# A change to a kernel

A Trainium2 kernel in Tile for eight cores. Each change is traced through the code before it is run; then its result is given, and at the end why.

## The reference

~~~python
import numpy as np
import jax
import jax.numpy as jnp
def _softmax(x, axis=-1):
    return jax.nn.softmax(x, axis=axis)
def _gelu(x):
    return jax.nn.gelu(x, approximate=True)
def _silu(x):
    return jax.nn.silu(x)
def _sigmoid(x):
    return jax.nn.sigmoid(x)
def _layernorm(x, axis=-1, eps=1e-05):
    m = jnp.mean(x, axis=axis, keepdims=True)
    v = jnp.var(x, axis=axis, keepdims=True)
    return (x - m) / jnp.sqrt(v + eps)
def _scatter_add(tgt, idx, src, axis=0):
    return tgt.at[idx].add(src)
def _segment_sum(src, seg, n):
    return jax.ops.segment_sum(src, seg, n)
kernel_name = 'mk_adaln_d1_jaxref_r8_361d2b'
def setup_float32(seed: int=0):
    np.random.seed(seed)
    _w = jnp.asarray
    def _L0_attn_setup():
        import jax, jax.numpy as jnp
        import numpy as np
        import math
        B, T, E = (2, 256, 256)
        G, QPG, D = (4, 4, 128)
        def sinusoidal_pe(t, d, dtype):
            pos = jnp.arange(t, dtype=jnp.float32)[:, None]
            i = jnp.arange(0, d, 2, dtype=jnp.float32)
            inv_freq = jnp.exp(-(jnp.log(10000.0) * i / d))
            ang = pos * inv_freq
            pe = jnp.zeros((t, d), dtype=jnp.float32)
            pe = pe.at[:, 0::2].set(jnp.sin(ang)).at[:, 1::2].set(jnp.cos(ang))
            return pe.astype(dtype)
        key = jax.random.key(0)
        ks = jax.random.split(key, 6)
        s = lambda fan_in: 1.0 / math.sqrt(fan_in)
        return {'x': jax.random.normal(ks[0], (B, T, E), dtype=jnp.float32), 'wq': jax.random.uniform(ks[1], (E, G * QPG * D), jnp.float32, -s(E), s(E)), 'bq': jax.random.uniform(ks[2], (G * QPG * D,), jnp.float32, -s(E), s(E)), 'wkv': jax.random.uniform(ks[3], (E, 2 * G * D), jnp.float32, -s(E), s(E)), 'bkv': jax.random.uniform(ks[4], (2 * G * D,), jnp.float32, -s(E), s(E)), 'wo': jax.random.uniform(ks[5], (G * QPG * D, E), jnp.float32, -s(G * QPG * D), s(G * QPG * D))}
    _L0_attn_in = _L0_attn_setup()
    def _L0_ffn_setup():
        import jax, jax.numpy as jnp
        import numpy as np
        NUM_EXPERTS_PER_TOK = 2
        key = jax.random.key(0)
        k1, k2, k3, k4 = jax.random.split(key, 4)
        B, S, D, O, E = (4, 256, 256, 256, 8)
        x = jax.random.normal(k1, (B, S, D), dtype=jnp.float32)
        gate_w = jax.random.normal(k2, (E, D), dtype=jnp.float32) * (1.0 / np.sqrt(D))
        expert_w = jax.random.normal(k3, (E, O, D), dtype=jnp.float32) * (1.0 / np.sqrt(D))
        expert_b = jax.random.normal(k4, (E, O), dtype=jnp.float32) * 0.01
        return {'x': x, 'gate_w': gate_w, 'expert_w': expert_w, 'expert_b': expert_b}
    _L0_ffn_in = _L0_ffn_setup()
    _L0_c = _w((lambda *s: np.random.randn(*s).astype(np.float32) * 0.05)(2, 256))
    _L0_wmod = _w((lambda *s: np.random.randn(*s).astype(np.float32) * 0.05)(256, 6 * 256) * 256 ** (-0.5))
    _d = {'L0_attn_x': _L0_attn_in['x'], 'L0_attn_wq': _L0_attn_in['wq'], 'L0_attn_bq': _L0_attn_in['bq'], 'L0_attn_wkv': _L0_attn_in['wkv'], 'L0_attn_bkv': _L0_attn_in['bkv'], 'L0_attn_wo': _L0_attn_in['wo'], 'L0_ffn_gate_w': _L0_ffn_in['gate_w'], 'L0_ffn_expert_w': _L0_ffn_in['expert_w'], 'L0_ffn_expert_b': _L0_ffn_in['expert_b'], 'L0_c': _L0_c, 'L0_wmod': _L0_wmod}
    _x0 = _d['L0_attn_x']
    _d['L0_attn_x'] = jax.random.normal(jax.random.fold_in(jax.random.key(0), 1), (2, 1024, 256), dtype=_x0.dtype)
    del _x0
    return _d
def reference_float32(L0_attn_x, L0_attn_wq, L0_attn_bq, L0_attn_wkv, L0_attn_bkv, L0_attn_wo, L0_ffn_gate_w, L0_ffn_expert_w, L0_ffn_expert_b, L0_c, L0_wmod):
    def _L0_attn_ref(x, wq, bq, wkv, bkv, wo):
        import jax, jax.numpy as jnp
        import numpy as np
        import math
        B, T, E = (2, 256, 256)
        G, QPG, D = (4, 4, 128)
        def sinusoidal_pe(t, d, dtype):
            pos = jnp.arange(t, dtype=jnp.float32)[:, None]
            i = jnp.arange(0, d, 2, dtype=jnp.float32)
            inv_freq = jnp.exp(-(jnp.log(10000.0) * i / d))
            ang = pos * inv_freq
            pe = jnp.zeros((t, d), dtype=jnp.float32)
            pe = pe.at[:, 0::2].set(jnp.sin(ang)).at[:, 1::2].set(jnp.cos(ang))
            return pe.astype(dtype)
        b, t, e = x.shape
        q = (x @ wq + bq).reshape(b, t, G, QPG, D).transpose(0, 2, 3, 1, 4)
        kv = (x @ wkv + bkv).reshape(b, t, G, 1, 2 * D).transpose(0, 2, 3, 1, 4)
        k, v = (kv[..., :D], kv[..., D:])
        pe = sinusoidal_pe(t, D, x.dtype)
        q = q + pe
        k = k + pe
        scores = jnp.einsum('bgqtd,bgksd->bgqts', q, k) / math.sqrt(D)
        causal = jnp.tril(jnp.ones((t, t), dtype=bool))
        scores = jnp.where(causal, scores, -jnp.inf)
        probs = jax.nn.softmax(scores, axis=-1)
        out = jnp.einsum('bgqts,bgksd->btgqd', probs, v).reshape(b, t, G * QPG * D)
        return out @ wo
    def _L0_ffn_ref(x, gate_w, expert_w, expert_b):
        import jax, jax.numpy as jnp
        import numpy as np
        NUM_EXPERTS_PER_TOK = 2
        B, S, D = x.shape
        xf = x.reshape(B * S, D)
        gate_logits = xf @ gate_w.T
        top_vals, top_idx = jax.lax.top_k(gate_logits, NUM_EXPERTS_PER_TOK)
        w = jax.nn.softmax(top_vals.astype(jnp.float32), axis=-1).astype(x.dtype)
        y_all = jnp.einsum('td,eod->teo', xf, expert_w) + expert_b[None, :, :]
        y_sel = jnp.take_along_axis(y_all, top_idx[:, :, None], axis=1)
        out = jnp.sum(y_sel * w[:, :, None], axis=1)
        return out.reshape(B, S, -1)
    x = L0_attn_x
    mod = (_silu(L0_c) @ L0_wmod).reshape(L0_c.shape[0], 6, 1, -1)
    sa, ca, ga, sb, cb, gb = (mod[:, 0], mod[:, 1], mod[:, 2], mod[:, 3], mod[:, 4], mod[:, 5])
    ga = (2 * (ga >= 0) - 1) * jnp.maximum(jnp.abs(ga), 0.25)
    gb = (2 * (gb >= 0) - 1) * jnp.maximum(jnp.abs(gb), 0.25)
    h = _layernorm(x, axis=-1) * (1 + ca) + sa
    x = x + ga * _L0_attn_ref(h, L0_attn_wq, L0_attn_bq, L0_attn_wkv, L0_attn_bkv, L0_attn_wo)
    h = _layernorm(x, axis=-1) * (1 + cb) + sb
    x = x + gb * _L0_ffn_ref(h, L0_ffn_gate_w, L0_ffn_expert_w, L0_ffn_expert_b)
    return x
_drawn_inputs = setup_float32
def setup_float32(seed=0):
    import zlib
    import numpy as np
    out = dict(_drawn_inputs(seed))
    spreads = {}
    factors = {'L0_attn_wq': 6.173,
     'L0_attn_bq': 8.0,
     'L0_attn_wkv': 3.393,
     'L0_attn_bkv': 5.693,
     'L0_attn_wo': 3.031,
     'L0_ffn_expert_b': 38.134}
    for name, (base, spread) in spreads.items():
        noise = np.random.default_rng([zlib.crc32(name.encode()), seed]).standard_normal(out[name].shape)
        drawn = base * np.exp(spread * noise) if base else spread * noise
        out[name] = jnp.asarray(drawn.astype(out[name].dtype))
    for name, factor in factors.items():
        out[name] = (out[name] * factor).astype(out[name].dtype)
    return out
def setup_inputs():
    return {k: jnp.asarray(v).astype(jnp.bfloat16) for k, v in setup_float32(0).items()}
def reference(**inputs):
    out = reference_float32(**{k: v.astype(jnp.float32) for k, v in inputs.items()})
    return jax.tree.map(lambda v: v.astype(jnp.bfloat16), out)
~~~

## The kernel

This version passes the check below. Parts that the changes do not touch are left out, as marked.

~~~python
import ml_dtypes
import numpy as np
import concourse.bass as bass
from concourse import mybir
BF = mybir.dt.bfloat16
F32 = mybir.dt.float32
ALU = mybir.AluOpType
ACT = mybir.ActivationFunctionType
T = 1024
E = 256
D = 128
NH = 4
SCALE = float(1.0 / np.sqrt(128.0))
EPS = 1e-5
RL_MIN = 1e-30
RL_MAX = 1e30
def input_shard_spec():
    grp = ("core_b", "hbm")
    return {
        "L0_attn_x": ("core_a", None, None),
        "L0_attn_wq": (None, grp),
        "L0_attn_bq": (grp,),
        "L0_attn_wkv": (None, grp),
        "L0_attn_bkv": (grp,),
        "L0_attn_wo": (grp, None),
        "L0_ffn_expert_w": (("core_a", "core_b", "hbm"), None, None),
    }
def _bf(a):
    return np.ascontiguousarray(a, dtype=np.float32).astype(ml_dtypes.bfloat16)
def _pe_t():
    pos = np.arange(T, dtype=np.float32)[:, None]
    i = np.arange(0, D, 2, dtype=np.float32)
    inv_freq = np.exp(-(np.log(np.float32(10000.0)) * i / np.float32(D))).astype(np.float32)
    ang = pos * inv_freq
    pe = np.zeros((T, D), dtype=np.float32)
    pe[:, 0::2] = np.sin(ang)
    pe[:, 1::2] = np.cos(ang)
    return _bf(pe.T)
def _sel():
    s = np.zeros((5, 128, 128), dtype=np.float32)
    for q in range(128):
        s[4, q, (q % 8) * 16 + q // 8] = 1.0
    for t in range(4):
        for k in range(128):
            b, i = k // 64, k % 16
            s[t, k, b * 64 + t * 16 + i] = 1.0
    return _bf(s.transpose(1, 0, 2))
def kernel(tc, ins, outs):
# ... lines 49 to 65 left out
    ):
        V, S, P, G = nc.vector, nc.scalar, nc.tensor, nc.gpsimd
        x_sb = cp.tile([128, 8, E], BF, name="x_sb")
        x_res = cp.tile([128, 8, E], BF, name="x_res")
        c3 = cp.tile([3, E], BF, name="c3")
        wmod_sb = cp.tile([128, 2, 6 * E], BF, name="wmod_sb")
        wkv_sb = cp.tile([128, 2, 256], BF, name="wkv_sb")
        wq_sb = cp.tile([128, 2, 512], BF, name="wq_sb")
        peT = cp.tile([128, T], BF, name="peT")
        b6 = cp.tile([6, D], BF, name="b6")
        ew_sb = cp.tile([128, 2, E], BF, name="ew_sb")
        wo_sb = cp.tile([128, NH, E], BF, name="wo_sb")
        gw_sb = cp.tile([8, E], BF, name="gw_sb")
        eb_sb = cp.tile([16, E], BF, name="eb_sb")
        sel = cp.tile([128, 5, 128], BF, name="sel")
        ident = cp.tile([128, 128], BF, name="ident")
        ones_bf = cp.tile([128, 128], BF, name="ones_bf")
        eps_t = cp.tile([128, 1], F32, name="eps_t")
        warm = cp.tile([128, 512], BF, name="warm")
        s6 = cp.tile([128, 2, 8], BF, name="s6")
        sg = cp.tile([128, 2, 4], F32, name="sg")
        modT = cp.tile([128, 16, 4], F32, name="modT")
        ca1 = cp.tile([128, 2], F32, name="ca1")
        gT = cp.tile([128, 2, 2, 4], F32, name="gT")
        gc1 = cp.tile([128, 2, 2, 4], F32, name="gc1")
        gc2 = cp.tile([128, 2, 2, 4], F32, name="gc2")
        hT = [cp.tile([128, T], BF, name=f"hT{k}") for k in range(2)]
        mv = cp.tile([128, 8, 2], F32, name="mv")
        rstd = cp.tile([128, 8], F32, name="rstd")
        xn = cp.tile([128, 8, E], BF, name="xn")
        bT = cp.tile([128, 8], F32, name="bT")
        KT = cp.tile([128, T], BF, name="KT")
        QT = cp.tile([128, NH, T], BF, name="QT")
        rla = cp.tile([128, 8, NH], F32, name="rla")
        Va = cp.tile([128, 8, 130], BF, name="Va")
        wo_ga = cp.tile([128, NH, E], BF, name="wo_ga")
        gaR = cp.tile([128, E], BF, name="gaR")
        gwT = cp.tile([128, 2, 8], BF, name="gwT")
        bmask = cp.tile([128, 2], F32, name="bmask")
        sb2 = cp.tile([128, 2, 2], BF, name="sb2")
        sbe = cp.tile([2, E], BF, name="sbe")
        sbG = cp.tile([2, 8, E], BF, name="sbG")
        sbr = cp.tile([16, E], BF, name="sbr")
        sgR = cp.tile([128, 8], F32, name="sgR")
        selm = cp.tile([128, 4, 128], BF, name="selm")
        qident = cp.tile([128, 128], BF, name="qident")
        sbW = cp.tile([16, E], BF, name="sbW")
        gbR = cp.tile([128, E], F32, name="gbR")
        cbR = cp.tile([128, E], F32, name="cbR")
        sbR = cp.tile([128, E], F32, name="sbR")
        WeT = cp.tile([128, 8, 2, E], BF, name="WeT")
        ewT = cp.tile([128, 2, E], BF, name="ewT")
        PIECES = ((0, 4, E), (4, 3, E + 2), (7, 1, E + 4))
        pay = [cp.tile([128, n * w], BF, name=f"pay{q}") for q, n, w in PIECES]
        rcv = [cp.tile([128, n * w], BF, name=f"rcv{q}") for q, n, w in PIECES]
        fin = [cp.tile([128, 8, E], BF, name=f"fin{p}") for p in range(2)]
        mine = [cp.tile([128, E], BF, name=f"mine{p}") for p in range(2)]
        rcv_s = [cp.tile([128, 4 * E], BF, name=f"rcv_s{p}") for p in range(2)]
        fin_s = [cp.tile([128, 8, E], BF, name=f"fin_s{p}") for p in range(2)]
        mine_s = [cp.tile([128, E], BF, name=f"mine_s{p}") for p in range(2)]
# ... lines 126 to 131 left out
        ) as cc, tc.manual_schedule():
            def all_gather(dst, src, sem):
                inc = cc.remote_dma_broadcast_einops(dst, src, remote_sem=sem, repeat="R p f -> S p R f")
                cc.wait_inc(sem, inc, acquire=[dst])
            def all_to_all(dst, src, sem):
                inc = cc.remote_dma_broadcast_einops(dst, src, remote_sem=sem, rearrange="R (S i) f -> S (R i) f")
                cc.wait_inc(sem, inc, acquire=[dst])
# ... lines 139 to 173 left out
            def warm_up(n, pool=psM, tag="m"):
                pw = pool.tile([128, 512], F32, tag=tag, name="ps_warm")
                for _ in range(n):
                    P.matmul(pw[:], lhsT=warm[:, 0:128], rhs=warm[:], start=True, stop=True)
            def mod_matmuls(lo, hi, pool=psM, tag="m"):
                psm = pool.tile([128, 512], F32, tag=tag, name="ps_mod")
# ... lines 180 to 189 left out
                hi_t = cp.tile([128, 8, 4], F32, name=f"modhi{lo}")
                V.tensor_copy(hi_t[:, 0 : hi - lo, 0:3], v[:, :, 0:3])
                return v, hi_t
            def mod_finish(lo, hi, v, hi_t):
                V.tensor_tensor(modT[:, lo:hi, 0:3], hi_t[:, 0 : hi - lo, 0:3], v[:, :, 3:6], ALU.add)
            reps = {}
            def rep_of(name, src, own=False):
                reps[name] = []
                for k in range(2):
                    t = cp.tile([128, 128], BF, name=f"rep_{name}{k}")
                    if own:
                        G.tensor_copy(t[:], src[:, k, 0:1].broadcast_to([128, 128]))
                    else:
                        G.tensor_copy(
                            t[:].rearrange("p (b m) -> p b m", b=2),
                            src[:, k, 1:3].unsqueeze(2).broadcast_to([128, 2, 64]),
                        )
                    reps[name].append(t)
            def row_of(name):
                psr = psM.tile([128, 512], F32, tag="m", name="ps_row")
                for k in range(2):
                    P.matmul(
                        psr[:, k * 128 : (k + 1) * 128], lhsT=reps[name][k][:], rhs=ident[:], start=True, stop=True
                    )
                return psr[:, 0:E]
            def stats(ns):
                sts = []
                for n in ns:
                    st = wp.tile([128, 6], F32, tag="st", bufs=4, name="st")
                    V.bn_stats(st[:], x_sb[:, n, :])
                    sts.append(st)
                for n, st in zip(ns, sts):
                    V.bn_aggr(mv[:, n, :], st[:])
            def rstd_of(dst, var):
                t1 = wp.tile([128, 8], F32, tag="lnv", name="lnv")
                n = dst.shape[1]
                S.activation(t1[:, 0:n], var, ACT.Ln, bias=eps_t[:])
                S.activation(dst, t1[:, 0:n], ACT.Exp, scale=-0.5)
            def normalise(n, eng=V):
                eng.tensor_scalar(
                    xn[:, n, :], x_sb[:, n, :], mv[:, n, 0:1], rstd[:, n : n + 1], ALU.subtract, ALU.mult
                )
            pst = {}
            def ln_transposes(n, w, pool=psM, tags=("m", "m")):
                if n % w == 0:
                    for k in range(2):
                        pst[k] = pool.tile([128, w * 128], BF, tag=tags[k], name=f"ps_t{k}")
                c = (n % w) * 128
                for k in range(2):
                    P.transpose(pst[k][:, c : c + 128], xn[:, n, k * 128 : (k + 1) * 128], ident[:])
            def hT_evac(cs, both=False):
                V.tensor_scalar(hT[0][:, cs], pst[0][:], ca1[:, 0:1], modT[:, 0, 0:1], ALU.mult, ALU.add)
                if both:
                    V.tensor_scalar(hT[1][:, cs], pst[1][:], ca1[:, 1:2], modT[:, 1, 0:1], ALU.mult, ALU.add)
                else:
                    S.activation(hT[1][:, cs], pst[1][:], ACT.Identity, bias=modT[:, 1, 0:1], scale=ca1[:, 1:2])
            def proj(cs, w, dst, bias, eng, pool, tag):
                n = cs.stop - cs.start
                ps = pool.tile([128, 512], F32, tag=tag, name="ps_qk")
# ... lines 249 to 257 left out
                else:
                    t = wp.tile([128, 512], BF, tag="qb", bufs=3, name="qb")
                    S.activation(t[:], ps[:], ACT.Identity, bias=bias)
                    V.tensor_tensor(dst, t[:], peT[:, cs], ALU.add)
            def k_proj(cs, eng, pool=psM, tag="m"):
                proj(cs, wkv_sb[:, :, 0:128], KT[:, cs], bT[:, 4:5], eng, pool, tag)
            def q_proj(cs, h, eng, pool=psS, tag="S"):
                proj(cs, wq_sb[:, :, h * 128 : (h + 1) * 128], QT[:, h, cs], bT[:, h : h + 1], eng, pool, tag)
            def v_proj(n0, n1, eng, pool=psM, tag="m"):
                psv = pool.tile([128, n1 - n0, 128], F32, tag=tag, name="ps_v")
                for n in range(n0, n1):
                    for k in range(2):
                        P.matmul(
                            psv[:, n - n0, :], lhsT=hT[k][:, n * 128 : (n + 1) * 128], rhs=wkv_sb[:, k, 128:256],
                            start=(k == 0), stop=(k == 1),
                        )
                if eng == "dve":
                    V.tensor_copy(Va[:, n0:n1, 0:128], psv[:])
                else:
                    S.copy(Va[:, n0:n1, 0:128], psv[:])
            pts = {}
            acc_o = {}
            LAST_BANK = ((0, 0), (0, 1), (1, 0), (0, 2))
            def s_unit(qt, kb):
                pss = psS.tile([128, 512], F32, tag="S", name="ps_s")
# ... lines 283 to 286 left out
                pt = pp.tile([128, 512], BF, tag="P", name="pt")
# ... lines 288 to 295 left out
            def pv_unit(qt, kb, first, last):
                if first:
                    acc_o[0] = psO.tile([128, 512], F32, tag="oA", name="ps_oA")
                    acc_o[1] = psO.tile([128, 512], F32, tag="oB", name="ps_oB")
                pt = pts.pop((qt, kb))
                for h in range(NH):
                    i, c = LAST_BANK[h] if qt == 7 else (h // 2, h % 2)
                    P.matmul(
                        acc_o[i][:, c * 129 : c * 129 + 129],
# ... lines 305 to 311 left out
            def o_evac(qt):
                at, rls, ovs = [], [], []
                for i in range(2):
                    ov = acc_o[i][:, 0:258].rearrange("p (h c) -> p h c", h=2)
                    rl = rla[:, qt, 2 * i : 2 * i + 2]
                    V.reciprocal(rl, ov[:, :, 128])
                    rls.append(rl)
                    ovs.append(ov)
                for i in range(2):
                    t = wp.tile([128, 2, 128], BF, tag=f"at{i}", name="at")
                    if i == 1:
                        for h in range(2):
                            S.mul(t[:, h, :], ovs[i][:, h, 0:128], rls[i][:, h : h + 1])
                    else:
                        V.tensor_tensor(
                            t[:], ovs[i][:, :, 0:128], rls[i].unsqueeze(2).broadcast_to([128, 2, 128]), ALU.mult
                        )
                    at.append(t)
                at_of[qt] = at
            def o_transposes(qt):
                at = at_of.pop(qt)
                aT = [wp.tile([128, 2, 128], BF, tag=f"aT{i}", bufs=4, name="aT") for i in range(2)]
                psa = psM.tile([128, NH, 128], BF, tag="m", name="ps_at")
                for h in range(NH):
                    P.transpose(psa[:, h, :], at[h // 2][:, h % 2, :], sel[:, 4, :])
                for i in range(2):
                    V.tensor_scalar(aT[i][:], psa[:, 2 * i : 2 * i + 2, :], bT[:, 5:6], None, ALU.add)
                aT_of[qt] = aT
            def last_evac():
                ovs = [acc_o[0][:, 0:387].rearrange("p (h c) -> p h c", h=3), acc_o[1][:, 0:129]]
                rl = rla[:, 7, :]
                V.reciprocal(rl[:, 0:3], ovs[0][:, :, 128])
                V.reciprocal(rl[:, 3:4], ovs[1][:, 128:129])
                at01 = cp.tile([128, 2, 128], BF, name="at01")
                at2 = cp.tile([128, 128], BF, name="at2")
                at3 = cp.tile([128, 128], BF, name="at3")
# ... lines 348 to 350 left out
                S.mul(at2[:], ovs[1][:, 0:128], rl[:, 3:4])
                V.tensor_scalar(at3[:], ovs[0][:, 2, 0:128], rl[:, 2:3], None, ALU.mult)
                return at01, at2, at3
            def last_transposes(at01, at2, at3):
                aT01 = cp.tile([128, 2, 128], BF, name="aT01")
                aT2 = cp.tile([128, 128], BF, name="aT2")
                aT3 = cp.tile([128, 128], BF, name="aT3")
                pa = psM.tile([128, 2, 128], BF, tag="m", name="ps_a01")
                pb = psS.tile([128, 128], BF, tag="S", name="ps_a2")
                pc = psM.tile([128, 128], BF, tag="m", name="ps_a3")
# ... lines 361 to 363 left out
                P.transpose(pc[:], at3[:], sel[:, 4, :])
                V.tensor_scalar(aT01[:], pa[:], bT[:, 5:6], None, ALU.add)
                S.activation(aT2[:], pb[:], ACT.Identity, bias=bT[:, 5:6])
                V.tensor_scalar(aT3[:], pc[:], bT[:, 5:6], None, ALU.add)
                return aT01[:, 0, :], aT01[:, 1, :], aT2[:], aT3[:]
            def last_proj(aT):
                hf = E // 2
                ps = [psO.tile([128, 512], F32, tag="oAoB"[2 * i : 2 * i + 2], name="ps_lp") for i in range(2)]
# ... lines 372 to 378 left out
                V.scalar_tensor_tensor(
                    pay[2][:, 0:hf], x_res[:, 7, 0:hf], 0.25, ps[0][:, 0:hf], ALU.mult, ALU.add,
                    accum_out=pay[2][:, E : E + 1],
                )
                with nc.allow_low_precision(reason="the row sums travel as bf16, like the rows"):
                    S.activation(
                        pay[2][:, hf:E], ps[1][:, 0:hf], ACT.Identity, accum_out=pay[2][:, E + 1 : E + 2]
                    )
            def out_proj(qt):
                aT = aT_of.pop(qt)
                piece = 0 if qt < 4 else 1
                q0, _, w = PIECES[piece]
                c = (qt - q0) * w
                psp = psM.tile([128, 512], F32, tag="m", name="ps_p")
# ... lines 393 to 397 left out
                V.scalar_tensor_tensor(
                    pay[piece][:, c : c + E], x_res[:, qt, :], 0.25, psp[:, 0:E], ALU.mult, ALU.add,
                    accum_out=pay[piece][:, c + E : c + E + 1] if piece else None,
                )
            WOVEN, SLOW = range(2)
            def moe(p, mode, src, mine, fin, sems):
                ps1 = psM.tile([128, 512], F32, tag="m", name="ps_x1")
# ... lines 405 to 407 left out
                st = wp.tile([128, 6], F32, tag="st", bufs=4, name="st2")
                V.bn_stats(st[:], ps1[:, 0:E])
                mv2 = wp.tile([128, 2], F32, tag="mv2", name="mv2")
                V.bn_aggr(mv2[:], st[:])
                yield
                rs2 = wp.tile([128, 1], F32, tag="rs2", name="rs2")
                rstd_of(rs2[:], mv2[:, 1:2])
                xc = wp.tile([128, E], F32, tag="xc", name="xc")
                V.scalar_tensor_tensor(xc[:], ps1[:, 0:E], mv2[:, 0:1], cbR[:], ALU.subtract, ALU.mult)
                yield
                x1 = wp.tile([128, E], BF, tag="x1", name="x1")
                S.copy(x1[:], ps1[:, 0:E])
                h2 = wp.tile([128, E], BF, tag="h2", name="h2")
                V.scalar_tensor_tensor(h2[:], xc[:], rs2[:], sbR[:], ALU.mult, ALU.add)
                yield
                h2T = []
                if mode == WOVEN:
                    pst2 = psM.tile([128, 2, 128], BF, tag="m", name="ps_h2")
                    for k in range(2):
                        P.transpose(pst2[:, k, :], h2[:, k * 128 : (k + 1) * 128], ident[:])
                    t = wp.tile([128, 2, 128], BF, tag="h2Tw", name="h2Tw")
                    V.tensor_copy(t[:], pst2[:])
                    h2T = [t[:, 0, :], t[:, 1, :]]
                else:
                    for k in range(2):
                        pst2 = psM.tile([128, 128], BF, tag="m", name="ps_h2")
                        P.transpose(pst2[:], h2[:, k * 128 : (k + 1) * 128], ident[:])
                        t = wp.tile([128, 128], BF, tag=f"h2T{k}", name=f"h2T{k}")
                        if k == 0:
                            V.tensor_copy(t[:], pst2[:])
                        else:
                            S.copy(t[:], pst2[:])
                        h2T.append(t[:])
                yield
                psg = psM.tile([128, 512], F32, tag="m", name="ps_g")
                for k in range(2):
                    P.matmul(psg[:, 0:8], lhsT=h2T[k], rhs=gwT[:, k, :], start=(k == 0), stop=(k == 1))
                def y_mm(j):
                    if mode == WOVEN and j % 2 == 0:
                        psy = psO.tile([128, 512], F32, tag="acc", name="ps_y")
                    elif mode == WOVEN:
                        psy = psM.tile([128, 512], F32, tag="m", name="ps_y")
                    else:
                        psy = psS.tile([128, 512], F32, tag="S", name="ps_y")
                    for k in range(2):
                        P.matmul(
                            psy[:], lhsT=h2T[k], rhs=WeT[:, 2 * j : 2 * j + 2, k, :],
                            start=(k == 0), stop=(k == 1),
                        )
                    return psy
                psy = {}
                psy[0] = y_mm(0)
                yield
                lg_t = wp.tile([128, 8], F32, tag="lg", name="lg")
                V.tensor_copy(lg_t[:], psg[:, 0:8])
                lg = lg_t[:]
                mx = wp.tile([128, 8], F32, tag="mx", name="mx")
                V.max(mx[:], lg)
                nm = wp.tile([128, 1], F32, tag="nm", name="nm")
                V.tensor_scalar(nm[:], mx[:, 0:1], -1.0, None, ALU.mult)
                ee = wp.tile([128, 8], F32, tag="ee", name="ee")
                S.activation(ee[:], lg, ACT.Exp, bias=nm[:])
                yield
                ww = wp.tile([128, 8], F32, tag="ww", name="ww")
                sm = wp.tile([128, 1], F32, tag="sm", name="sm")
                V.scalar_tensor_tensor(ww[:], lg, mx[:, 1:2], ee[:], ALU.is_ge, ALU.mult, accum_out=sm[:])
                wb = wp.tile([128, 8], BF, tag="wb", name="wb")
                (V if mode == WOVEN else G).tensor_copy(wb[:], ww[:])
                psw = psM.tile([128, 128], BF, tag="m", name="ps_w")
                wT = wp.tile([8, 128], BF, tag="wT", name="wT")
                t1 = wp.tile([128, E], BF, tag="t1", name="t1")
                acc = wp.tile([128, E], F32, tag="acc", name="acc")
                def y_add(j):
                    for i in range(2):
                        e = 2 * j + i
                        y = psy[j][:, i * E : (i + 1) * E]
                        if e == 0:
                            V.tensor_scalar(acc[:], y, ww[:, 0:1], None, ALU.mult)
                        else:
                            V.scalar_tensor_tensor(acc[:], y, ww[:, e : e + 1], acc[:], ALU.mult, ALU.add)
                y_add(0)
                yield
                P.transpose(psw[0:8, :], wb[:], ident[:])
                V.tensor_copy(wT[:], psw[0:8, :])
                psy[1] = y_mm(1)
                y_add(1)
                yield
                psy[2] = y_mm(2)
                y_add(2)
                yield
                if mode == WOVEN:
                    psy[3] = psS.tile([128, 512], F32, tag="S", name="ps_y")
                    for k in range(2):
                        P.matmul(
                            psy[3][:], lhsT=h2T[k], rhs=WeT[:, 6:8, k, :], start=(k == 0), stop=(k == 1)
                        )
                    V.reciprocal(sm[:], sm[:])
                    yield
                    y7 = cp.tile([128, E], BF, name="y7")
                    S.mul(y7[:], psy[3][:, E : 2 * E], ww[:, 7:8])
                    yield
                    V.scalar_tensor_tensor(acc[:], psy[3][:, 0:E], ww[:, 6:7], acc[:], ALU.mult, ALU.add)
                    yield
                    psb = psS.tile([128, 512], F32, tag="S", name="ps_acc")
                else:
                    psy[3] = y_mm(3)
                    y_add(3)
                    V.reciprocal(sm[:], sm[:])
                    psb = psM.tile([128, 512], F32, tag="m", name="ps_acc")
                P.matmul(psb[:, 0:E], lhsT=wT[:], rhs=eb_sb[0:8, :], start=True, stop=(mode != WOVEN))
                if mode == WOVEN:
                    P.matmul(psb[:, 0:E], lhsT=ident[:], rhs=y7[:], start=False, stop=True)
                V.scalar_tensor_tensor(acc[:], psb[:, 0:E], 1.0, acc[:], ALU.mult, ALU.add)
                V.scalar_tensor_tensor(t1[:], acc[:], sm[:], gbR[:], ALU.mult, ALU.mult)
                yield
                V.tensor_tensor(mine[p][:], t1[:], x1[:], ALU.add)
                all_gather(fin[p][:], mine[p][:], sems[0])
            def fill(n):
                if n:
                    pw = psO.tile([128, 512], F32, tag="acc", name="ps_fill")
                for _ in range(n):
                    P.matmul(pw[:, 0:E], lhsT=ident[:], rhs=warm[:, 0:E], start=True, stop=True)
            def moe_last(src):
                ps1 = [psM.tile([128, 512], F32, tag="m", name=f"ps_x{i}") for i in range(2)]
                def x1_mm(t):
                    for c in (E, E + 1):
                        P.matmul(
                            ps1[0][:, E : E + 1], lhsT=selm[:, t, :], rhs=src[t][:, c : c + 1],
                            start=(t == 0 and c == E), stop=(t == 3 and c > E), skip_group_check=True,
                        )
                    for i in range(2):
                        P.matmul(
                            ps1[i][:, 0:E], lhsT=sel[:, t, :], rhs=src[t][:, 0:E], start=(t == 0 and i == 1),
                            stop=(t == 3), skip_group_check=True,
                        )
# ... lines 543 to 546 left out
                mean = cp.tile([128, 1], F32, name="mean")
                V.tensor_copy(mean[:], ps1[0][:, E : E + 1])
                xc = wp.tile([128, E], BF, tag="h2", name="xcb")
                V.scalar_tensor_tensor(xc[:], ps1[0][:, 0:E], ps1[0][:, E : E + 1], cbR[:], ALU.subtract, ALU.mult)
                junk = cp.tile([128, E], BF, name="junk")
                ssq = cp.tile([128, 1], F32, name="ssq")
                S.activation(junk[:], ps1[1][:, 0:E], ACT.Square, bias=mean[:], scale=-1.0, accum_out=ssq[:])
                lnv = cp.tile([128, 1], F32, name="lnv2")
                rs = cp.tile([128, 1], F32, name="rs")
                std = cp.tile([128, 1], F32, name="std")
# ... lines 557 to 559 left out
                bstd = cp.tile([128, 2], BF, name="bstd")
                yield
                G.tensor_scalar(bstd[:], bmask[:], std[:], None, ALU.mult)
                fill(FILL[3])
                pst2 = psS.tile([128, 2, 128], BF, tag="S", name="ps_h2")
                for k in range(2):
                    P.transpose(pst2[:, k, :], xc[:, k * 128 : (k + 1) * 128], ident[:])
                xT = cp.tile([128, 2, 128], BF, name="xT")
                V.tensor_copy(xT[:], pst2[:])
                fill(FILL[4])
                psg = psS.tile([128, 512], F32, tag="S", name="ps_g")
                for k in range(2):
                    P.matmul(psg[:, 0:8], lhsT=xT[:, k, :], rhs=gwT[:, k, :], start=(k == 0), stop=(k == 1))
                psy = []
                for j in range(4):
                    pool, tag = ((psS, "S"), (psO, "oA"), (psO, "oB"), (psS, "S"))[j]
                    psy.append(pool.tile([128, 512], F32, tag=tag, name="ps_y"))
                    for k in range(2):
                        P.matmul(
                            psy[j][:], lhsT=xT[:, k, :], rhs=WeT[:, 2 * j : 2 * j + 2, k, :],
                            start=(k == 0), stop=(k == 1),
                        )
                x1 = cp.tile([128, E], BF, name="x1b")
                S.copy(x1[:], ps1[1][:, 0:E])
                lg_t = wp.tile([128, 8], F32, tag="lg", name="lg")
                V.scalar_tensor_tensor(lg_t[:], psg[:, 0:8], rs[:], sgR[:], ALU.mult, ALU.add)
                lg = lg_t[:]
                mx = wp.tile([128, 8], F32, tag="mx", name="mx")
                V.max(mx[:], lg)
                dl = cp.tile([128, 8], F32, name="dl")
                V.tensor_scalar(dl[:], lg, mx[:, 0:1], None, ALU.subtract)
                ee = wp.tile([128, 8], F32, tag="ee", name="ee")
                S.activation(ee[:], dl[:], ACT.Exp)
                ys = cp.tile([128, 8, E], BF, name="ys")
                dg = cp.tile([128, 2, 128], BF, name="dg")
                def y(e):
                    return psy[e // 2][:, (e % 2) * E : (e % 2) * E + E]
                V.tensor_copy(ys[:, 0, :], y(0))
                S.copy(ys[:, 2, :], y(2))
                ww = wp.tile([128, 8], F32, tag="ww", name="ww")
                sm = wp.tile([128, 1], F32, tag="sm", name="sm")
                V.scalar_tensor_tensor(ww[:], lg, mx[:, 1:2], ee[:], ALU.is_ge, ALU.mult, accum_out=sm[:])
                wb = cp.tile([128, 2, 8], BF, name="wb2")
                G.tensor_tensor(
                    wb[:], ww[:].unsqueeze(1).broadcast_to([128, 2, 8]),
                    bstd[:].unsqueeze(2).broadcast_to([128, 2, 8]), ALU.mult,
                )
                psw = psM.tile([128, 128], BF, tag="m", name="ps_w")
                P.transpose(psw[0:16, :], wb[:].rearrange("p b e -> p (b e)"), ident[:])
                wT = cp.tile([16, 128], BF, name="wT2")
                for i in range(2):
                    V.tensor_scalar(dg[:, i, :], ident[:], ww[:, 2 * i : 2 * i + 1], None, ALU.mult)
                sums = cp.tile([128, 2, E], F32, name="ysum")
                V.reciprocal(sm[:], sm[:])
                V.tensor_scalar(sums[:, 0, :], y(1), ww[:, 1:2], None, ALU.mult)
                for e in (3, 4, 6):
                    S.mul(ys[:, e, :], y(e), ww[:, e : e + 1])
                S.copy(wT[:], psw[0:16, :])
                V.scalar_tensor_tensor(sums[:, 1, :], y(5), ww[:, 5:6], sums[:, 0, :], ALU.mult, ALU.add)
                V.scalar_tensor_tensor(ys[:, 7, :], y(7), ww[:, 7:8], sums[:, 1, :], ALU.mult, ALU.add)
                gs = cp.tile([128, E], F32, name="gs")
                G.tensor_scalar(gs[:], gbR[:], sm[:], rs[:], ALU.mult, ALU.mult)
                psb = psO.tile([128, 512], F32, tag="acc", name="ps_acc")
                order = (0, 2, 3, 4, 6, 8, 7)
                for n, e in enumerate(order):
                    P.matmul(
                        psb[:, 0:E],
                        lhsT=wT[:] if e == 8 else dg[:, e // 2, :] if e in (0, 2) else ident[:],
                        rhs=sbW[:] if e == 8 else ys[:, e, :],
                        start=(n == 0), stop=(n == 6),
                    )
                t1 = cp.tile([128, E], BF, name="t1b")
                V.tensor_tensor(t1[:], psb[:, 0:E], gs[:], ALU.mult)
                V.tensor_tensor(mine[1][:], t1[:], x1[:], ALU.add)
                sems = cc.sems[5:7] + cc.sems[11:13]
                for q in range(4):
                    rows = slice(q * 32, q * 32 + 32)
                    all_gather(fin[1][rows, :, :], mine[1][rows, :], sems[q])
                for q in range(4):
                    rows = slice(q * 32, q * 32 + 32)
                    t0 = 512 + (q % 2) * 256
                    ov = out[q // 2, t0 : t0 + 256, :].rearrange("(m r) e -> m (r e)", r=8)
                    (nc.sync, nc.scalar)[q % 2].dma_start(out=ov, in_=fin[1][rows, :, :].rearrange("p r e -> p (r e)"))
            def store(p, fin, eng):
                ov = out[:, p * 512 : (p + 1) * 512, :].rearrange("b (m r) e -> b m (r e)", r=8)
                eng.dma_start(out=ov, in_=fin[p][:].rearrange("p r e -> p (r e)"))
            def slow_path():
                pay_s = cp.tile([128, 8 * E], BF, name="pay_s")
                maskw = cp.tile([128, 2 * T], F32, name="maskw")
# ... lines 649 to 653 left out
                with tc.For_i(0, 8, 1) as qt:
                    aTs = [wp.tile([128, 128], BF, tag=f"aTs{h}", name="aTs") for h in range(NH)]
                    for h in range(NH):
                        sm_t = wp.tile([128, T], F32, tag="sm_t", name="sm_t")
                        for i in range(2):
                            pss = psS.tile([128, 512], F32, tag="S", name="ps_ss")
# ... lines 660 to 667 left out
                        nmx = wp.tile([128, 1], F32, tag="nmx", name="nmx")
                        V.tensor_reduce(nmx[:], sm_t[:], mybir.AxisListType.X, ALU.max, negate=True)
                        pb = wp.tile([128, T], BF, tag="pb", name="pb")
                        ls = wp.tile([128, 1], F32, tag="ls", name="ls")
                        S.activation(pb[:], sm_t[:], ACT.Exp, bias=nmx[:], accum_out=ls[:])
                        psp_t = psM.tile([128, 8, 128], BF, tag="m", name="ps_pt")
                        for kb in range(8):
                            P.transpose(psp_t[:, kb, :], pb[:, kb * 128 : (kb + 1) * 128], ident[:])
                        pT = wp.tile([128, 8, 128], BF, tag="pT", name="pT")
                        V.tensor_copy(pT[:], psp_t[:])
                        pso_s = psM.tile([128, 512], F32, tag="m", name="ps_os")
                        for kb in range(8):
                            P.matmul(
                                pso_s[:, 0:128], lhsT=pT[:, kb, :], rhs=Va[:, kb, 0:128], start=(kb == 0), stop=(kb == 7)
                            )
                        V.reciprocal(ls[:], ls[:])
                        at_s = wp.tile([128, 128], BF, tag="at_s", name="at_s")
                        V.tensor_scalar(at_s[:], pso_s[:, 0:128], ls[:], None, ALU.mult)
                        psa_s = psM.tile([128, 128], BF, tag="m", name="ps_as")
                        P.transpose(psa_s[:], at_s[:], sel[:, 4, :])
                        V.tensor_scalar(aTs[h][:], psa_s[:], bT[:, 5:6], None, ALU.add)
                    psp = psM.tile([128, 512], F32, tag="m", name="ps_ps")
                    for h in range(NH):
                        P.matmul(psp[:, 0:E], lhsT=aTs[h][:], rhs=wo_ga[:, h, :], start=(h == 0), stop=(h == NH - 1))
                    V.scalar_tensor_tensor(
                        pay_s[:, bass.ds(qt * E, E)], x_res[:, bass.ds(qt, 1), :].rearrange("p o e -> p (o e)"), 0.25,
                        psp[:, 0:E], ALU.mult, ALU.add,
                    )
                for p in range(2):
# ... lines 697 to 704 left out
            psc = psM.tile([128, 512], BF, tag="m", name="ps_c")
            for k in range(2):
                P.transpose(psc[:, k * 4 : k * 4 + 3], c3[:, k * 128 : (k + 1) * 128], ident[0:3, 0:3])
            cv = psc[:, 0:8].rearrange("p (k c) -> p k c", k=2)[:, :, 0:3]
            warm_up(3, psS, "S")
            stats((0, 1))
            lnv0 = wp.tile([128, 8], F32, tag="lnv", name="lnv")
# ... lines 712 to 715 left out
            for n in (2, 3):
                st = wp.tile([128, 6], F32, tag="st", bufs=4, name="st")
                V.bn_stats(st[:], x_sb[:, n, :])
                sts.append(st)
            V.tensor_scalar(sg[:, :, 0:3], sg[:, :, 0:3], 1.0, None, ALU.add)
            V.bn_aggr(mv[:, 2, :], sts[0][:])
            V.bn_aggr(mv[:, 3, :], sts[1][:])
            rstd_of(rstd[:, 2:4], mv[:, 2:4, 1])
            V.reciprocal(sg[:, :, 0:3], sg[:, :, 0:3])
            V.tensor_tensor(s6[:, :, 0:3], sg[:, :, 0:3], cv, ALU.mult)
            V.tensor_tensor(sg[:, :, 0:3], sg[:, :, 0:3], cv, ALU.mult)
# ... lines 727 to 731 left out
            psm = psO.tile([128, 512], F32, tag="acc", name="ps_mod0")
            mods = [(j, ch, k) for j in range(2) for ch in range(4) for k in range(2)]
            for n, (j, ch, k) in enumerate(mods):
                P.matmul(
                    psm[:, ch * 4 : ch * 4 + 3], lhsT=wmod_sb[:, k, ch * 128 : (ch + 1) * 128],
# ... lines 737 to 739 left out
            pmv = psm[:, 0:16].rearrange("p (n c) -> p n c", c=4)
            V.tensor_scalar(ca1[:], pmv[:, 2:4, 0], 1.0, None, ALU.add)
            V.tensor_copy(modT[:, 0:2, 0:3], pmv[:, 0:2, 0:3])
            ln_transposes(0, 2)
            ln_transposes(1, 2)
            qa, qb = slice(0, 256), slice(256, 512)
            hT_evac(qa)
            psc2 = psO.tile([128, 512], BF, tag="acc", name="ps_c2")
# ... lines 748 to 754 left out
            q_proj(qa, 3, "act", psM, "m")
            ln_transposes(2, 2, psO, ("oA", "oB"))
            ln_transposes(3, 2, psO, ("oA", "oB"))
            hT_evac(qb)
            stats((5, 6, 7))
            hh = slice(512, 1024)
            def second_half():
                gsrc = modT[:, 4:16, :].rearrange("p (a b) c -> p a b c", a=2)[:, :, 0:2, 0:3]
                rstd_of(rstd[:, 4:8], mv[:, 4:8, 1])
                q_proj(qb, 0, "dve", psO, "acc")
                k_proj(qb, "act")
                v_proj(0, 2, "dve")
# ... lines 767 to 774 left out
                yield
                v, hi_t = mod_matmuls(4, 12, psO, "acc")
                for n in range(4, 8):
                    ln_transposes(n, 4)
                v_proj(2, 4, "act", psS, "S")
                mod_finish(4, 12, v, hi_t)
                hT_evac(hh, both=True)
# ... lines 782 to 784 left out
                k_proj(hh, "dve")
                V.tensor_scalar(gc1[:, :, :, 0:3], gc1[:, :, :, 0:3], -1.0, None, ALU.add)
                yield
                q_proj(hh, 1, "dve")
# ... lines 789 to 798 left out
                q_proj(hh, 2, "dve")
                S.copy(gaR[:], row_of("ga"))
                yield
                v_proj(4, 8, "act")
# ... lines 803 to 807 left out
            def middle():
                psw = psM.tile([128, 2, E], BF, tag="m", name="ps_we")
                for ko in range(2):
                    for kd in range(2):
                        P.transpose(
                            psw[:, kd, ko * 128 : (ko + 1) * 128], ew_sb[:, ko, kd * 128 : (kd + 1) * 128], ident[:]
                        )
                V.tensor_copy(ewT[:], psw[:])
                all_gather(
                    WeT[:].rearrange("p r k f -> p r (k f)"), ewT[:].rearrange("p k f -> p (k f)"), cc.sems[0]
                )
                nc.gpsimd.dma_start(out=eb_sb[8:16, :], in_=eb[:, :])
                yield
                S.copy(sbR[:], row_of("sb"))
                yield
                pse = psO.tile([128, 512], F32, tag="acc", name="ps_sbe")
# ... lines 824 to 830 left out
                S.activation(cbR[:], row_of("cb"), ACT.Identity, bias=1.0)
                V.tensor_scalar(selm[:], sel[:, 0:4, :], 1.0 / E, None, ALU.mult)
                G.memset(pay[1][:].rearrange("p (t c) -> p t c", t=3)[:, :, E + 1 : E + 2], 0.0)
                yield
                S.copy(gbR[:], row_of("gb"))
                V.tensor_scalar(qident[:], ident[:], 0.25, None, ALU.mult)
                yield
                psg = psM.tile([128, 1024], BF, tag="m", name="ps_gw")
# ... lines 839 to 845 left out
                pss = psM.tile([128, 512], F32, tag="m", name="ps_sg")
# ... lines 847 to 849 left out
                yield
                V.tensor_tensor(sbW[:], sbr[:], eb_sb[:], ALU.add)
                yield
            s_list = [(qt, kb) for qt in range(8) for kb in [qt] + list(range(qt))]
            p_list = [(qt, kb) for qt in range(8) for kb in list(range(qt)) + [qt]]
            LAG = 3
            NS = len(s_list)
            O_STEP = {0: 11, 1: 12, 2: 13, 3: 14, 4: 24, 5: 31, 6: 35}
            MOE0_AT = (19, 20, 21, 22, 24, 25, 26, 28, 29, 31)
            seq, n = [], 0
            for m in range(len(p_list) + LAG):
                n = m - LAG
                if m < NS:
                    seq.append(("S", m))
                if n >= 0:
                    seq.append(("P", n))
            i = 0
            while i < len(seq) - 2:
# ... lines 868 to 881 left out
            for kind, idx in seq:
                if kind == "S":
# ... lines 884 to 889 left out
                    if step < LAG:
                        for f in fillers:
                            next(f, None)
                    continue
                qt, kb = p_list[idx]
# ... lines 895 to 898 left out
                if kb == qt and qt < 7:
# ... lines 900 to 902 left out
                    o_evac(qt)
                    events.setdefault(n + 2, []).append(("T", qt))
                    events.setdefault(max(n + 4, O_STEP.get(qt, 0)), []).append(("O", qt))
                for what, q in events.pop(n, []):
                    if what == "T":
                        o_transposes(q)
                    else:
                        out_proj(q)
                        if q == 3:
# ... lines 912 to 914 left out
                for f in fillers:
                    next(f, None)
                if n in MOE0_AT:
                    next(moe0)
# ... lines 919 to 921 left out
            FILL = (1, 1, 0, 3, 1)
# ... lines 923 to 928 left out
            okc = cp.tile([128, 8 * NH], F32, name="okc")
            okb = cp.tile([128, 1], BF, name="okb")
# ... lines 931 to 938 left out
            pso = psS.tile([128, 512], F32, tag="S", name="ps_ok")
            P.matmul(pso[:, 0:1], lhsT=ones_bf[:], rhs=okb[:], start=True, stop=True)
            V.tensor_scalar(
                pay[2][:, E + 2 : E + 4], pso[:, 0:1].broadcast_to([128, 2]), float(128 * 8 * NH), None, ALU.is_equal
            )
            next(moe0)
# ... lines 945 to 956 left out
            bad_t = cp.tile([1, 1], mybir.dt.int32, name="bad")
            psf = psM.tile([128, 512], F32, tag="m", name="ps_flag")
# ... lines 959 to 964 left out
~~~

## The check

Each version is built for the chip and then run in the instruction-level simulator with its race detector on. The run must end, and the outputs must be finite and agree with the reference within bounds. A version can fail by a data race, a semaphore race, a deadlock, NaN or inf, wrong values, a read of memory that it has not written, or a refusal by the build. The simulator fills memory that was never written with NaN and refuses most reads of bytes that still belong to an earlier tile. Tile gives a tile its slot at its first write; tiles of one tag take their slots in the order in which the code first writes them, while other ready work may be reordered; a deadlock over slots is found when the kernel is built.

## Change 1, to the kernel above

~~~diff
--- before.py
+++ after.py
@@ -570,15 +570,21 @@
                 psg = psS.tile([128, 512], F32, tag="S", name="ps_g")
                 for k in range(2):
                     P.matmul(psg[:, 0:8], lhsT=xT[:, k, :], rhs=gwT[:, k, :], start=(k == 0), stop=(k == 1))
-                psy = []
-                for j in range(4):
-                    pool, tag = ((psS, "S"), (psO, "oA"), (psO, "oB"), (psS, "S"))[j]
-                    psy.append(pool.tile([128, 512], F32, tag=tag, name="ps_y"))
+                psw = psM.tile([128, 128], BF, tag="m", name="ps_w")
+                yp = []
+                for j, (pool, tag) in enumerate(((psS, "S"), (psO, "oA"), (psO, "oB"), (psS, "S"), (psM, "m"))):
+                    yp.append(pool.tile([128, 512], F32, tag=tag, name="ps_y"))
+                def y(e):
+                    return yp[e // 2][:, (e % 2) * E : (e % 2) * E + E] if e < 6 else yp[e - 3][:, 0:E]
+                def y_mm(j):
+                    es = slice(2 * j, 2 * j + 2) if j < 3 else slice(j + 3, j + 4)
+                    n = (es.stop - es.start) * E
                     for k in range(2):
                         P.matmul(
-                            psy[j][:], lhsT=xT[:, k, :], rhs=WeT[:, 2 * j : 2 * j + 2, k, :],
-                            start=(k == 0), stop=(k == 1),
-                        )
+                            yp[j][:, 0:n], lhsT=xT[:, k, :], rhs=WeT[:, es, k, :], start=(k == 0), stop=(k == 1)
+                        )
+                for j in range(4):
+                    y_mm(j)
                 x1 = cp.tile([128, E], BF, name="x1b")
                 S.copy(x1[:], ps1[1][:, 0:E])
                 lg_t = wp.tile([128, 8], F32, tag="lg", name="lg")
@@ -592,8 +598,6 @@
                 S.activation(ee[:], dl[:], ACT.Exp)
                 ys = cp.tile([128, 8, E], BF, name="ys")
                 dg = cp.tile([128, 2, 128], BF, name="dg")
-                def y(e):
-                    return psy[e // 2][:, (e % 2) * E : (e % 2) * E + E]
                 V.tensor_copy(ys[:, 0, :], y(0))
                 S.copy(ys[:, 2, :], y(2))
                 ww = wp.tile([128, 8], F32, tag="ww", name="ww")
@@ -604,29 +608,27 @@
                     wb[:], ww[:].unsqueeze(1).broadcast_to([128, 2, 8]),
                     bstd[:].unsqueeze(2).broadcast_to([128, 2, 8]), ALU.mult,
                 )
-                psw = psM.tile([128, 128], BF, tag="m", name="ps_w")
                 P.transpose(psw[0:16, :], wb[:].rearrange("p b e -> p (b e)"), ident[:])
+                y_mm(4)
                 wT = cp.tile([16, 128], BF, name="wT2")
                 for i in range(2):
                     V.tensor_scalar(dg[:, i, :], ident[:], ww[:, 2 * i : 2 * i + 1], None, ALU.mult)
-                sums = cp.tile([128, 2, E], F32, name="ysum")
-                V.reciprocal(sm[:], sm[:])
-                V.tensor_scalar(sums[:, 0, :], y(1), ww[:, 1:2], None, ALU.mult)
-                for e in (3, 4, 6):
+                ysum = cp.tile([128, E], F32, name="ysum")
+                V.tensor_scalar(ysum[:], y(1), ww[:, 1:2], None, ALU.mult)
+                for e in (3, 4, 5, 7):
                     S.mul(ys[:, e, :], y(e), ww[:, e : e + 1])
-                S.copy(wT[:], psw[0:16, :])
-                V.scalar_tensor_tensor(sums[:, 1, :], y(5), ww[:, 5:6], sums[:, 0, :], ALU.mult, ALU.add)
-                V.scalar_tensor_tensor(ys[:, 7, :], y(7), ww[:, 7:8], sums[:, 1, :], ALU.mult, ALU.add)
+                V.tensor_copy(wT[:], psw[0:16, :])
+                V.scalar_tensor_tensor(ys[:, 6, :], y(6), ww[:, 6:7], ysum[:], ALU.mult, ALU.add)
                 gs = cp.tile([128, E], F32, name="gs")
                 G.tensor_scalar(gs[:], gbR[:], sm[:], rs[:], ALU.mult, ALU.mult)
                 psb = psO.tile([128, 512], F32, tag="acc", name="ps_acc")
-                order = (0, 2, 3, 4, 6, 8, 7)
+                order = (0, 2, 3, 8, 4, 5, 6, 7)
                 for n, e in enumerate(order):
                     P.matmul(
                         psb[:, 0:E],
                         lhsT=wT[:] if e == 8 else dg[:, e // 2, :] if e in (0, 2) else ident[:],
                         rhs=sbW[:] if e == 8 else ys[:, e, :],
-                        start=(n == 0), stop=(n == 6),
+                        start=(n == 0), stop=(n == 7),
                     )
                 t1 = cp.tile([128, E], BF, name="t1b")
                 V.tensor_tensor(t1[:], psb[:, 0:E], gs[:], ALU.mult)
~~~

### Trace

1. The hunks, in order.
 - Hunk 1, first part: `psy` becomes `yp` with five tiles on tags S, oA, oB, S, m. `psw` on psM tag "m" is declared earlier. `y(e)` is redefined there.
 - Hunk 1, second part: `y_mm(j)` takes experts 2j, 2j+1 for j < 3 and one expert for j = 3 and 4. It runs for j = 0..3 at once.
 - Hunk 2: the old `y(e)` goes.
 - Hunk 3, first part: the old `psw` declaration goes, and `y_mm(4)` follows the transpose.
 - Hunk 3, second part: `sums` [128, 2, E] becomes `ysum` [128, E]. The line `V.reciprocal(sm[:], sm[:])` is among the removed lines. ScalarE now scales 3, 4, 5, 7; VectorE copies wT and forms ys[6] from experts 6 and 1.
 - Hunk 3, third part: `order` has eight entries, with stop at n == 7.

2. Are the expert indices right? For j = 0, `es` is 0:2 and n = 512; j = 2 gives 4:6 and 512. For j = 3, `slice(j + 3, j + 4)` is 6:7 and n = 256. For j = 4 it is 7:8 and n = 256. `y(5)` is yp[2][:, 256:512]; `y(6)` is `yp[e - 3]` = yp[3][:, 0:256]; `y(7)` is yp[4][:, 0:256]. WeT is [128, 8, 2, E], so `WeT[:, 6:7, k, :]` holds 256 columns for an output of 256. Every read names columns that were written, and each output fits one 2 KiB bank.

3. Can the slots of tag "m" deadlock? The number of buffers of psM is in lines left out. First writes on "m" in moe_last run ps1[0], ps1[1], psw, yp[4]. The printed readers of ps1[0] are `mean` and `xc`; of ps1[1], the Square and `S.copy(x1[:], ps1[1][:, 0:E])`. All of these are written before the psw transpose, and none of them depends on psw or yp[4]. Declaring psw earlier takes no slot, since its first write is still `P.transpose(psw[0:16, :], ...)`. With two buffers yp[4] would wait for the x1 copy, with three for the readers of ps1[0]; in either case those instructions stand ahead in the code. No cycle appears in the printed lines.

4. Tag "S": pst2, psg, yp[0], yp[3], as before. If yp[3] has to wait for psg, the release is the `lg_t` instruction, which needs only psg, `rs` and `sgR`. TensorE waiting there does not block VectorE's path to it. Tags oA and oB still take one tile each here.

5. Do two engines meet in one PSUM bank? yp[0] is read by VectorE alone (y(0), y(1)); yp[1] by ScalarE (2, 3); yp[2] by ScalarE (4, 5); yp[3] by VectorE (6); yp[4] by ScalarE (7). psw is written by TensorE and read by VectorE, a semaphore dependency on the tile. y_mm(4) writes another tile, and two live tiles never share a bank. Nothing collides.

6. Operands. `V.tensor_copy(wT[:], psw[0:16, :])` reads bf16 from PSUM into SBUF, which the Trainium skill's PSUM page permits for VectorE at element-aligned addresses. The ys[6] instruction has one tensor input in PSUM (y(6)) and one in SBUF (ysum), so the limit of one PSUM tensor input is kept. `ysum` is written by the tensor_scalar before that read, in the same name and full width. ys[5] and ys[7] are written by the S.mul loop, ys[6] by VectorE, and ys[1] is neither written nor read.

7. Does the accumulation cover all experts once? The order is 0, 2, 3, 8, 4, 5, 6, 7. Experts 0 and 2 go through dg[0] and dg[1], made from ww columns 0 and 2 on unscaled copies. Experts 3, 4, 5, 7 are scaled on ScalarE. ys[6] is ww6·y6 + ww1·y1. Entry 8 is the bias through wT and sbW. That gives each expert once, start at n = 0 and stop at n = 7, the eighth entry. psb has its own "acc" slot, and the group is not mixed with another. The sum in psb is therefore Σ ww·y plus the bias term, still unnormalised.

8. Who normalises it now? `sm` is written by `V.scalar_tensor_tensor(ww[:], lg, mx[:, 1:2], ee[:], ALU.is_ge, ALU.mult, accum_out=sm[:])`, so it holds the sum of the selected exponentials. The former code then ran `V.reciprocal(sm[:], sm[:])`. Its reader is unchanged: `G.tensor_scalar(gs[:], gbR[:], sm[:], rs[:], ALU.mult, ALU.mult)`. Both ops are multiply, so gs is gb · sum · rs where it was gb · rs / sum. Could a reciprocal stand elsewhere? From the write of sm to the read in gs every line is printed or in the diff, and none inverts it. The left-out lines of moe_last precede the allocation of this sm tile. ww and dg are not divided either, and t1 is just `psb · gs`. So the softmax division is missing and the product with the sum takes its place.

9. How large is that? With dl = lg − max, the top expert's exponential is 1 and the second's is exp(−gap), so sm = 1 + exp(−gap) lies between 1 and 2. The FFN term is too large by sm², between 1 and 4. For a gap of 0.5, sm is about 1.61 and the factor about 2.6. The gate gb has magnitude at least 0.25 by the reference's clamp, and expert outputs are of order one, as the layernormed row meets weights scaled by 1/sqrt(D). With `expert_b` scaled by 38, a bias of spread about 0.38 adds to that. Output errors of a few tenths then occur in all rows of `mine[1]`, which are the second 512 tokens of each batch. The values stay finite: sm is bounded by about 2.

10. Could another fault come first? Race, slots, shapes and memory reads closed above on the printed lines. gs reads sm after its accumulator write, an ordinary cross-engine dependency on the tile, so it reads defined data. bf16 output of ys[6] has no accum_out, so low-precision accumulation does not arise.

11. Weighing. The index rework, the split fourth bank and the longer accumulation order look consistent. The removed reciprocal leaves its consumer multiplying by the raw sum on every schedule, over half of the output. The bounds of the check are not printed, but an error of a few tenths against outputs of order one should exceed them. The forecast is a build that completes, a run that ends, and finite but wrong outputs.

Verdict before the run: it gives wrong values (chance of passing: 3 in 100).

### Result

The version gave wrong values.

~~~text
AssertionError: relative error 2.003682e-01 > 2e-2
assert 0.2003681762693207 < 0.02
~~~

## Trying a fix

Steps 8 and 9 found it: `gs` multiplies by the raw sum `sm`, between 1 and 2, where it should multiply by its inverse. The message gives only a relative error, 0.2004 against 2e-2, which fits finite rows scaled wrongly in `mine[1]`. The repair restores `V.reciprocal(sm[:], sm[:])` before `gs`.

~~~diff
--- before.py
+++ after.py
@@ -615,4 +615,5 @@
                     V.tensor_scalar(dg[:, i, :], ident[:], ww[:, 2 * i : 2 * i + 1], None, ALU.mult)
                 ysum = cp.tile([128, E], F32, name="ysum")
+                V.reciprocal(sm[:], sm[:])
                 V.tensor_scalar(ysum[:], y(1), ww[:, 1:2], None, ALU.mult)
                 for e in (3, 4, 5, 7):
~~~

With `sm` inverted before `gs` reads it, the unnormalised sum in `psb` is divided once, as in the passing kernel. `ww` and `dg` do not use `sm`, so nothing is divided twice. The patch adds no tile and no slot. The remaining risk is a second fault hidden by the first, in the five `yp` tiles or the eight-entry order; the printed shapes and indices agree, so a pass is likely. Chance of passing: 93 in 100.

The patched version passed the check.

The pass confirms that the missing reciprocal was the fault, and shows no second one in the check; the patched version was not run on a chip. The patch cures the fault: `sm` is inverted once, after its accumulator write and before `gs` reads it. It gives up no part of the change. In `moe` both modes still have their own `V.reciprocal(sm[:], sm[:])`, so no other printed place needs mending.

## Why change 1 failed

The deciding rule comes from the code and the reference: the two gate weights must be divided by their sum, once. `ww` stays undivided here, and `gs` is the one place where this code brings in a factor made from `sm`. Before the change, the in-place reciprocal between the accumulator write and `gs` supplied it. A chip would be harmed too, because the program itself computes the wrong product; that is not run.

The trace in hindsight. The forecast was right, and step 8 decided it: every line from the write of `sm` to its read in `gs` was followed, and none inverts it. Recounts agree: eight entries in `order` with stop at 7, 256 columns for experts 6 and 7, a factor of sm² between 1 and 4, and 1.61 squared about 2.6. Step 9's few tenths "in all rows" is too broad: where the gap is wide, sm is near 1 and the error is small. Step 3 left the psM buffer count open, since it stands in left-out lines, and step 9 estimated magnitudes without the check's bound. The result settles that the error exceeds the bound; the pass of the patched version settles, for the check, the slot and bank doubts of steps 3 to 5.

To carry over. When a change rewrites a block of sums and deletes an in-place update such as `V.reciprocal(sm[:], sm[:])`, check every later reader of that tile for which of the two values it expects.
